# A change to a kernel

A Trainium2 kernel in raw Bass. Each change is traced through the code before it is run; then its result is given, and at the end why.

## The kernel

This version passes the check below.

~~~python
from contextlib import ExitStack
import concourse.bass as bass
from concourse import mybir
from concourse.alu_op_type import AluOpType as ALU
FP32 = mybir.dt.float32
BF16 = mybir.dt.bfloat16
FP16 = mybir.dt.float16
INT32 = mybir.dt.int32
ACT = mybir.ActivationFunctionType
AX = mybir.AxisListType
P = 128
BIG = 1.0e30
LN_EPS = 1e-5
COS_EPS = 1e-4
ROUND_H = 1.5 * 2.0 ** 12
SCALE_L = 2.0 ** 12
SCALE_V = 2.0 ** 8
V_LIMIT = 2.0 ** 6
EXPONENT = 0x7F800000
FP16_MAX = 65504.0
SCALE_QK = 2.0 ** 6
class Chain:
    def __init__(self, engine, semaphore, base=0):
        self.engine, self.semaphore, self.base, self.count = engine, semaphore, base, 0
    def step(self, instruction):
        instruction.then_inc(self.semaphore, 1)
        self.count += 1
        self.engine.wait_ge(self.semaphore, self.base + self.count)
def build_program(nc, a, out):
    x_d, adj_d = a["x"], a["adj"]
    N = x_d.shape[0]
    NT = N // P
    CH = 512
    NCH = N // CH
    TPC = CH // P
    HID = a["L0_ffn_W1"].shape[1]
    KB = HID // P
    NE = a["L0_ffn_Wg"].shape[1]
    HALF = 64
    NGATE = 3
    NRING = 4
    with ExitStack() as ctx:
        def sb(name, shape, dtype=FP32):
            return ctx.enter_context(nc.sbuf_tensor(name, shape, dtype))
        def sem(name):
            return ctx.enter_context(nc.semaphore(name))
        X = sb("X", [P, NT, P])
        FV = sb("FV", [P, NT, P + 2])
        F = FV[:, :, 0:P]
        FT = sb("FT", [P, N + HALF])
        MASK = sb("MASK", [P, NT, N], BF16)
        MASKT = sb("MASKT", [P, NT, N], BF16)
        identity = sb("identity", [P, P])
        identity_b = sb("identity_b", [P, P], BF16)
        ones = sb("ones", [P, P])
        rank = sb("rank", [P, NE])
        WT = sb("WT", [P, 2, P])
        W1 = sb("W1", [P, HID])
        b1 = sb("b1", [P, KB])
        Wg = sb("Wg", [P, KB, NE])
        bg = sb("bg", [P, NE])
        Wfc = sb("Wfc", [P, P])
        w_att = sb("w_att", [P, 2])
        b_att = sb("b_att", [P, 2])
        bfc = sb("bfc", [P, P])
        watt = sb("watt", [P, 2, P])
        batt = sb("batt", [P, 1])
        stats = sb("stats", [P, NT, 6])
        meanvar = sb("meanvar", [P, NT, 2])
        var = sb("var", [P, NT])
        std = sb("std", [P, NT])
        rstd = sb("rstd", [P, NT])
        newton = sb("newton", [P, NT])
        empty = sb("empty", [P, TPC])
        den = sb("den", [P, TPC])
        rden = sb("rden", [P, TPC])
        wrow = sb("wrow", [P, TPC])
        s_src = sb("s_src", [P, NT])
        s_dst = sb("s_dst", [P, NT])
        s_max = sb("s_max", [P, NT])
        s_shift = sb("s_shift", [P, NT])
        lg = sb("lg", [P, NE]); nmx = sb("nmx", [P, 1]); ex = sb("ex", [P, NE]); se = sb("se", [P, 1])
        rs = sb("rs", [P, 1]); pr = sb("pr", [P, NE]); pm = sb("pm", [P, 1]); cand = sb("cand", [P, NE])
        cm = sb("cm", [P, 1]); wsel = sb("wsel", [P, NE])
        WORK = 10752
        work = sb("work", [P, WORK])
        def region(at, words, pattern=None, **sizes):
            view = work[:, at:at + words]
            return view.rearrange(pattern, **sizes) if pattern else view
        QKT = [region(w * N, N).bitcast(FP16).rearrange("p (w n) -> p w n", w=2) for w in range(2)]
        adj_rows = [work[:, 2 * N + s * N:3 * N + s * N].bitcast(INT32) for s in range(2)]
        QK = region(4 * N, 2 * CH, "p (t w d) -> p t w d", t=TPC, w=2)
        Wraw = region(4 * N + 2 * CH, 2 * P, "p (w d) -> p w d", w=2)
        RING = 3 * N + CH
        arg = [FT[:, CH * k:CH * (k + 1)] for k in range(NRING)]
        E = [region(RING + CH * k, CH) for k in range(NRING)]
        HT = [region(0, KB * CH, "p (k n) -> p k n", k=KB),
              FV[:].rearrange("p t d -> p (t d)")[:, 0:KB * CH].rearrange("p (k n) -> p k n", k=KB)]
        Wd = region(N, KB * NE * P, "p (k e c) -> p k e c", k=KB, e=NE)
        YB = region(3 * N, NE * P, "p (e c) -> p e c", e=NE)
        YW = region(3 * N + NE * P, NE * P, "p (e c) -> p e c", e=NE)
        bd = region(3 * N + 2 * NE * P, NE * P, "p (e c) -> p e c", e=NE)
        H2V = region(0, NT * (P + 2), "p (t d) -> p t d", t=NT)
        H2 = H2V[:, :, 0:P]
        s_row = region(NT * (P + 2), N)
        scratch = region(2 * N + HALF, N // 2).bitcast(BF16)
        diag = region(3 * N, CH, "p (t d) -> p t d", t=TPC)
        HH = region(0, N)
        SMALL = N
        c_, hc, sig_i = (region(SMALL + 2 * k, 2) for k in range(3))
        h_low = region(SMALL + 6, 1).bitcast(FP16)
        rounding = region(SMALL + 8, 3)
        h_sums = region(SMALL + 14, 3)
        h_steps = region(SMALL + 18, 4).bitcast(FP16).rearrange("p (q s) -> p q s", q=2)
        Z = region(SMALL + 24, 16, "p (q s) -> p q s", q=2)
        v_max = region(SMALL + 46, 1)
        v_pow = region(SMALL + 47, 1)
        v_inv = region(SMALL + 48, 1)
        result = region(3 * N, N, "p (c t d) -> p c t d", c=NCH, t=TPC)
        mask_words = MASK[:, 0:3, :].rearrange("p t n -> p (t n)").bitcast(FP32)
        U = mask_words[:, 0:NGATE * P].rearrange("p (g d) -> p g d", g=NGATE)
        V = mask_words[:, NGATE * P:2 * NGATE * P].rearrange("p (g d) -> p g d", g=NGATE)
        bias_rows = mask_words[:, 2 * NGATE * P:3 * NGATE * P].rearrange("p (g d) -> p g d", g=NGATE)
        gate_bias = mask_words[0:1, 2 * NGATE * P:3 * NGATE * P].rearrange("p (g d) -> p g d", g=NGATE)
        Vres = mask_words[:, 3 * NGATE * P:4 * NGATE * P].rearrange("p (g d) -> p g d", g=NGATE)
        Vparts = mask_words[:, 4 * NGATE * P:5 * NGATE * P].bitcast(FP16).rearrange("p (g s d) -> p g s d", g=NGATE, s=2)
        VH_AT = 5 * NGATE * P
        Vlow = mask_words[:, VH_AT:VH_AT + NGATE * P // 2].bitcast(FP16).rearrange("p (g d) -> p g d", g=NGATE)
        psum = ctx.enter_context(nc.psum_tensor("psum", [P, 8, CH], FP32))
        def bank(k):
            return psum[:, k, :]
        def heads(c):
            return psum[:, 4 + 2 * (c % 2):6 + 2 * (c % 2), 0:2 * (P + 1)].rearrange("p b (s d) -> p b s d", d=P + 1)
        def bank_rows(k):
            return psum[:, k, :].rearrange("p (t d) -> p t d", d=P)
        x_loaded, wqk_loaded = sem("x_loaded"), sem("wqk_loaded")
        adj_loaded = [sem("adj_loaded_even"), sem("adj_loaded_odd")]
        ffn_loaded, gat_loaded, wd_loaded, rec_loaded = sem("ffn_loaded"), sem("gat_loaded"), sem("wd_loaded"), sem("rec_loaded")
        zeroed, constants = sem("zeroed"), sem("constants")
        dve_chain, norm_chain = sem("dve_chain"), sem("norm_chain")
        g0_stats = sem("g0_stats")
        norm_ready, norm_root = sem("norm_ready"), sem("norm_root")
        var_ready, std_ready = sem("var_ready"), sem("std_ready")
        f_ready = sem("f_ready")
        wt_transposed, wt_copied = sem("wt_transposed"), sem("wt_copied")
        ft_transposed, ft_copied = sem("ft_transposed"), sem("ft_copied")
        qk_ready, qk_squared, qk_scaled = sem("qk_ready"), sem("qk_squared"), sem("qk_scaled")
        qk_transposed, upper_ready, lower_ready = sem("qk_transposed"), sem("upper_ready"), sem("lower_ready")
        mask_rows, mask_transposed = sem("mask_rows"), sem("mask_transposed")
        mask_copied = sem("mask_copied")
        g = []
        for layer in range(2):
            g.append({name: sem(f"g{layer}_{name}") for name in (
                "s_ready", "arg_ready", "e_ready", "e_used", "rows_added", "chain", "diag_ready", "shift_row_ready")})
        ht_ready, ht_gelu = sem("ht_ready"), sem("ht_gelu")
        y_ready, y_taken, lg_ready, ex_ready = sem("y_ready"), sem("y_taken"), sem("lg_ready"), sem("ex_ready")
        x_chain, x_stats = sem("x_chain"), sem("x_stats")
        h2_ready, h2_taken = sem("h2_ready"), sem("h2_taken")
        w_chain, w_ready, scol_ready = sem("w_chain"), sem("w_ready"), sem("scol_ready")
        srow_ready, srow_copied, mask_free = sem("srow_ready"), sem("srow_copied"), sem("mask_free")
        bias_zeroed, rec_start = sem("bias_zeroed"), sem("rec_start")
        i_summed, g_summed, o_summed = sem("i_summed"), sem("g_summed"), sem("o_summed")
        i_ready, g_ready, o_ready, tanh_ready = sem("i_ready"), sem("g_ready"), sem("o_ready"), sem("tanh_ready")
        o_negated, h_ready, low_ready = sem("o_negated"), sem("h_ready"), sem("low_ready")
        state_ready, hc_ready = sem("state_ready"), sem("hc_ready")
        out_transposed, result_ready, stored = sem("out_transposed"), sem("result_ready"), sem("stored")
        block = ctx.enter_context(nc.Block())
        @block.sync
        def _(sp):
            sp.dma_start(X[:], x_d.rearrange("(t p) d -> p t d", p=P)).then_inc(x_loaded, 16)
            for pair, base in (("Wq", 0), ("Wk", 1)):
                sp.dma_start(Wraw[:, base, :], a[f"L0_gnn_{pair}"]).then_inc(wqk_loaded, 16)
            adj_pairs = adj_d.rearrange("(b s p) n -> b s p n", s=2, p=P)
            with sp.Fori(0, NT // 2) as b:
                for s in range(2):
                    sp.wait_ge(mask_rows, 2 * b + s + 1)
                    sp.dma_start(adj_rows[s], adj_pairs[bass.ds(b, 1), s, :, :].rearrange("b p n -> p (b n)")).then_inc(adj_loaded[s], 16)
            sp.wait_ge(g[0]["rows_added"], NCH + 1)
            for k in range(KB):
                sp.dma_start(Wd[:, k, :, :], a["L0_ffn_Wd"][:, k * P:(k + 1) * P, :].rearrange("e p c -> p e c")).then_inc(wd_loaded, 16)
            sp.dma_start(bd, a["L0_ffn_bd"].rearrange("(o e) c -> o e c", o=1).to_broadcast([P, NE, P])).then_inc(wd_loaded, 16)
            sp.wait_ge(bias_zeroed, 1)
            for k, name in enumerate(("i", "c", "o")):
                sp.dma_start(U[:, k, :], a[f"L1_ffn_U_{name}"]).then_inc(rec_loaded, 16)
                sp.dma_start(V[:, k, :], a[f"L1_ffn_V_{name}"]).then_inc(rec_loaded, 16)
                sp.dma_start(gate_bias[:, k, :], a[f"L1_ffn_b_{name}"].rearrange("(o d) -> o d", o=1)).then_inc(rec_loaded, 16)
            out_chunks = out.rearrange("(c t p) d -> c p t d", p=P, t=TPC)
            for c in range(NCH):
                sp.wait_ge(result_ready, c + 1)
                sp.dma_start(out_chunks[c], result[:, c, :, :]).then_inc(stored, 16)
            sp.wait_ge(stored, 16 * NCH)
        @block.gpsimd
        def _(pool):
            pool.memset(identity[:], 1.0).then_inc(zeroed, 1)
            pool.memset(identity_b[:], 1.0).then_inc(zeroed, 1)
            pool.memset(ones[:], 1.0).then_inc(constants, 1)
            for e in range(NE):
                pool.memset(rank[:, e:e + 1], float(NE - e)).then_inc(constants, 1)
            pool.memset(FV[:, :, P:P + 1], 1.0).then_inc(constants, 1)
            pool.wait_ge(zeroed, 2)
            for m in (identity, identity_b):
                pool.affine_select(out=m[:], in_=m[:], compare_op=ALU.is_equal, fill=0.0, base=0,
                                   pattern=[[-1, P]], channel_multiplier=1).then_inc(constants, 1)
        @block.tensor
        def _(pe):
            pe.wait_ge(constants, NE + 4)
            pe.wait_ge(wqk_loaded, 32)
            for w in range(2):
                last = nc.tensor.transpose(bank_rows(0)[:, w, :], Wraw[:, w, :], identity[:])
            last.then_inc(wt_transposed, 1)
            pe.wait_ge(wt_copied, 1)
            def transpose_rows(n, chunks, b0=0):
                for c in chunks:
                    pe.wait_ge(f_ready, n * NCH + c + 1)
                    if c >= 2:
                        pe.wait_ge(ft_copied, n * NCH + c - 1)
                    for t in range(TPC):
                        last = nc.tensor.transpose(bank_rows(b0 + c % 2)[:, t, :], F[:, TPC * c + t, :], identity[:])
                    last.then_inc(ft_transposed, 1)
            transpose_rows(0, range(NCH))
            pe.wait_ge(ft_copied, NCH)
            def transpose_mask(it):
                b0 = 4 * (it % 2)
                pe.wait_ge(mask_rows, it + 3)
                pe.wait_ge(mask_copied, it + 1)
                into = psum[:, b0:b0 + 2, :].rearrange("p b n -> p (b n)").bitcast(BF16)
                for j in range(NT):
                    last = nc.tensor.transpose(
                        into[:, j * P:(j + 1) * P],
                        MASK[:, it, j * P:(j + 1) * P], identity_b[:])
                last.then_inc(mask_transposed, 1)
            for c in range(NCH):
                pe.wait_ge(qk_scaled, c + 1)
                for t in range(TPC):
                    last = nc.tensor.matmul(psum[:, 2 + t // 2, (t % 2) * 2 * P:(t % 2 + 1) * 2 * P],
                                            FT[:, (TPC * c + t) * P:(TPC * c + t + 1) * P],
                                            WT[:].rearrange("p w d -> p (w d)"), start=True, stop=True)
                last.then_inc(qk_ready, 1)
                for it in range(max(c * TPC - 2, 0), c * TPC + 2):
                    transpose_mask(it)
                pe.wait_ge(qk_scaled, c + 2)
                pe.wait_ge(upper_ready, c + 1)
                pe.wait_ge(lower_ready, c + 1)
                for w in range(2):
                    for t in range(TPC):
                        last = nc.tensor.transpose(bank_rows(6 + w)[:, t, :], QK[:, t, w, :], identity[:])
                last.then_inc(qk_transposed, 1)
            transpose_mask(NT - 2)
            transpose_mask(NT - 1)
            pe.wait_ge(upper_ready, NCH + 1)
            pe.wait_ge(lower_ready, NCH + 1)
            pe.wait_ge(mask_copied, NT + 2)
            def attend(s, c, values, ahead):
                for j in range(NT):
                    ahead(j)
                    pe.wait_ge(s["e_ready"], c * NT + j + 1)
                    if j == 0 and c >= 2:
                        pe.wait_ge(s["rows_added"], c)
                    for t in range(TPC):
                        last = nc.tensor.matmul(heads(c)[:, t // 2, t % 2, :], E[j % NRING][:, t * P:(t + 1) * P],
                                                values[:, j, 0:P + 1], start=j == 0 and t % 2 == 0, stop=j == NT - 1,
                                                skip_group_check=True)
                    last.then_inc(s["e_used"], 1)
            s = g[0]
            def score(c, j):
                pe.wait_ge(s["arg_ready"], c * NT + j + 1)
                for q_part, k_part in ((0, 1), (1, 0), (0, 0)):
                    last = nc.tensor.matmul(bank(j % NRING), QKT[q_part][:, 0, j * P:(j + 1) * P],
                                            QKT[k_part][:, 1, bass.ds(c * CH, CH)],
                                            start=q_part < k_part, stop=q_part == k_part)
                last.then_inc(s["s_ready"], 1)
            def scores_ahead(c, last_chunk=False):
                def ahead(j):
                    if j + 2 < NT:
                        score(c, j + 2)
                    elif not last_chunk:
                        score(c + 1, j + 2 - NT)
                return ahead
            score(0, 0)
            score(0, 1)
            for c in range(NCH):
                attend(s, c, FV, scores_ahead(c, last_chunk=c == NCH - 1))
            def hidden(c):
                for k in range(KB):
                    pe.wait_ge(ht_gelu, c * KB + k + 1)
                    nc.tensor.matmul(bank(6 + k % 2), W1[:, k * P:(k + 1) * P], FT[:, c * CH:(c + 1) * CH],
                                     start=True, stop=True).then_inc(ht_ready, 1)
            transpose_rows(1, range(NCH))
            pe.wait_ge(ffn_loaded, 64)
            pe.wait_ge(ft_copied, 2 * NCH)
            hidden(0)
            pe.wait_ge(wd_loaded, 16 * (KB + 1))
            for c in range(NCH):
                for t in range(TPC):
                    pe.wait_ge(y_taken, c * TPC + t + 1)
                    b0 = 3 * (t % 2)
                    for k in range(KB):
                        if t == 0:
                            pe.wait_ge(ht_gelu, c * KB + k + 3)
                        lhsT = HT[c % 2][:, k, t * P:(t + 1) * P]
                        nc.tensor.matmul(bank(b0 + 2)[:, 0:NE], lhsT, Wg[:, k, :], start=k == 0, stop=k == KB - 1)
                        for half in range(2):
                            last = nc.tensor.matmul(
                                bank(b0 + half), lhsT,
                                Wd[:, k, half * NE // 2:(half + 1) * NE // 2, :].rearrange("p e c -> p (e c)"),
                                start=k == 0, stop=k == KB - 1)
                    last.then_inc(y_ready, 1)
                    if t == 1 and c + 1 < NCH:
                        hidden(c + 1)
            pe.wait_ge(y_taken, NT + 2)
            transpose_rows(2, range(2))
            pe.wait_ge(w_ready, 1)
            for c in range(NCH):
                pe.wait_ge(ft_copied, 2 * NCH + c + 1)
                if c >= 2:
                    pe.wait_ge(srow_copied, c - 1)
                nc.tensor.matmul(bank(4 + c % 2), watt[:, 1, :], FT[:, c * CH:(c + 1) * CH],
                                 start=True, stop=True).then_inc(srow_ready, 1)
                if c < 2:
                    transpose_rows(2, (c + 2,))
            for c in range(NCH):
                if c >= 2:
                    pe.wait_ge(h2_taken, c - 1)
                for t in range(TPC):
                    i = TPC * c + t
                    last = nc.tensor.matmul(bank_rows(2 + c % 2)[:, t, :], FT[:, i * P:(i + 1) * P], Wfc[:],
                                            start=True, stop=True)
                last.then_inc(h2_ready, 1)
                for t in range(TPC):
                    i = TPC * c + t
                    last = nc.tensor.matmul(bank(6)[:, 2 * i:2 * i + 2], FT[:, i * P:(i + 1) * P], w_att[:],
                                            start=True, stop=True)
            last.then_inc(scol_ready, 1)
            pe.wait_ge(h2_taken, NCH)
            s = g[1]
            def shift_row(c):
                pe.wait_ge(s["diag_ready"], c + 1)
                nc.tensor.matmul(psum[:, bass.ds(c, 1), :].rearrange("p o n -> p (o n)"), ones[:],
                                 diag.rearrange("p t d -> p (t d)"), start=True, stop=True).then_inc(s["shift_row_ready"], 1)
            def shift_ahead(c):
                def ahead(j):
                    if j == NT - 2 and c + 1 < NCH:
                        shift_row(c + 1)
                return ahead
            shift_row(0)
            for c in range(NCH):
                attend(s, c, H2V, shift_ahead(c))
            def keep_busy(b, times):
                for part in range(times):
                    nc.tensor.matmul(bank(b)[:, HALF:CH], identity_b[:], MASKT[:, part % NGATE, 0:CH - HALF],
                                     start=False, stop=False, skip_group_check=True)
            keep_busy(1, 28)
            transpose_rows(3, range(2), b0=6)
            def gate_biases(k, gate):
                nc.tensor.matmul(bank(NGATE * k + gate)[:, 0:HALF], bias_rows[:, gate, :], ones[:, 0:HALF],
                                 start=True, stop=False, skip_group_check=True)
            def gate_inputs(k, gate, at):
                nc.tensor.matmul(bank(NGATE * k + gate)[:, 0:HALF], U[:, gate, :], FT[:, at:at + HALF],
                                 start=False, stop=False, skip_group_check=True)
            pe.wait_ge(rec_start, 1)
            pe.wait_ge(ft_copied, 3 * NCH + 1)
            for gate in range(NGATE):
                gate_biases(0, gate)
                gate_inputs(0, gate, 0)
            transpose_rows(3, range(2, NCH), b0=6)
            pe.wait_ge(ft_copied, 4 * NCH)
            for t in range(N):
                    k, col, q = t // HALF % 2, t % HALF, t % 2
                    def gate_sum(gate, summed):
                        into = bank(NGATE * k + gate)[:, col:col + 1]
                        for part in range(1, -1, -1):
                            nc.tensor.matmul(into, Vparts[:, gate, part, :], h_steps[:, q, 2:3],
                                             start=False, stop=False, skip_group_check=True)
                        if gate == 0:
                            pe.wait_ge(low_ready, t + 1)
                        nc.tensor.matmul(into, Vlow[:, gate, :], h_low[:, q:q + 1],
                                         start=False, stop=True, skip_group_check=True).then_inc(summed, 1)
                    pe.wait_ge(h_ready, t + 1)
                    gate_sum(0, i_summed)
                    gate_sum(1, g_summed)
                    gate_sum(2, o_summed)
                    keep_busy(NGATE * (1 - k) + 2, NGATE - col % 2 if 56 <= col < 62 else NGATE)
                    if t - col + HALF < N and col in (56, 58, 60):
                        gate_biases(1 - k, (col - 56) // 2)
                    if t - col + HALF < N and col in (57, 59, 61):
                        gate_inputs(1 - k, (col - 56) // 2, t - col + HALF)
            pe.wait_ge(state_ready, 2 * N)
            for c in range(NCH):
                if c >= 2:
                    pe.wait_ge(result_ready, c - 1)
                for t in range(TPC):
                    at = (TPC * c + t) * P
                    last = nc.tensor.transpose(bank_rows(c % 2)[:, t, :], HH[:, at:at + P], identity[:])
                last.then_inc(out_transposed, 1)
        @block.scalar
        def _(act):
            act.dma_start(W1[:], a["L0_ffn_W1"]).then_inc(ffn_loaded, 16)
            act.dma_start(b1[:], a["L0_ffn_b1"].rearrange("(k p) -> p k", p=P),
                          allow_slow_non_contiguous=True).then_inc(ffn_loaded, 16)
            act.dma_start(Wg[:], a["L0_ffn_Wg"].rearrange("(k p) e -> p k e", p=P)).then_inc(ffn_loaded, 16)
            act.dma_start(bg[:], a["L0_ffn_bg"].rearrange("(o e) -> o e", o=1).to_broadcast([P, NE])).then_inc(ffn_loaded, 16)
            act.dma_start(Wfc[:], a["L1_gnn_W_fc"]).then_inc(gat_loaded, 16)
            act.dma_start(bfc[:], a["L1_gnn_b_fc"].rearrange("(o d) -> o d", o=1).to_broadcast([P, P])).then_inc(gat_loaded, 16)
            for w in range(2):
                act.dma_start(watt[:, w, :], a["L1_gnn_w_att"].rearrange("(w o d) -> w o d", w=2, o=1)[w].to_broadcast([P, P])).then_inc(gat_loaded, 16)
            act.dma_start(batt[:], a["L1_gnn_b_att"].rearrange("(o d) -> o d", o=1).to_broadcast([P, 1])).then_inc(gat_loaded, 16)
            roots = [0]
            def root(n):
                roots[0] += 1
                act.wait_ge(var_ready, roots[0])
                nc.scalar.activation(std[:, 0:n], var[:, 0:n], ACT.Sqrt).then_inc(std_ready, 1)
            def copy_ft(n, b0=0):
                for c in range(NCH):
                    act.wait_ge(ft_transposed, n * NCH + c + 1)
                    nc.scalar.copy(FT[:, c * CH:(c + 1) * CH], bank(b0 + c % 2)).then_inc(ft_copied, 1)
            act.wait_ge(wt_transposed, 1)
            nc.scalar.copy(WT[:].rearrange("p w d -> p (w d)"), bank(0)[:, 0:2 * P]).then_inc(wt_copied, 1)
            root(NT)
            copy_ft(0)
            act.sem_inc(mask_copied, 2)
            act.sem_inc(upper_ready, 1)
            def copy_mask(c, m):
                it, b0 = c * TPC + m, 4 * (m % 2)
                act.wait_ge(mask_transposed, it + 1)
                nc.scalar.copy(MASKT[:, :, bass.ds(it * P, P)],
                               psum[:, b0:b0 + 2, :].rearrange("p b n -> p (b n)").bitcast(BF16)
                               .rearrange("p (j i) -> p j i", i=P)).then_inc(mask_copied, 1)
            def norms(c, first):
                act.wait_ge(qk_ready, c + 1)
                act.wait_ge(qk_transposed, c + 1)
                nc.scalar.activation(QK.rearrange("p t w d -> p (t w d)"), psum[:, 2:4, :].rearrange("p b n -> p (b n)"),
                                     ACT.Square).then_inc(qk_squared, 1)
                if not first:
                    copy_mask(c, -2)
                    copy_mask(c, -1)
                act.wait_ge(norm_ready, c + 1)
                nc.scalar.activation(std[:, 0:2 * TPC], var[:, 0:2 * TPC], ACT.Sqrt).then_inc(norm_root, 1)
                copy_mask(c, 0)
                copy_mask(c, 1)
                act.wait_ge(qk_transposed, c + 2)
                nc.scalar.copy(QKT[0][:, :, bass.ds(c * CH, CH)], psum[:, 6:8, :]).then_inc(upper_ready, 1)
            norms(0, True)
            with act.Fori(1, NCH) as c:
                norms(c, False)
            copy_mask(NCH, -2)
            copy_mask(NCH, -1)
            def exps(s, scale):
                for c in range(NCH):
                    for j in range(NT):
                        act.wait_ge(s["arg_ready"], c * NT + j + 1 + NRING)
                        if c * NT + j >= NRING:
                            act.wait_ge(s["e_used"], c * NT + j + 1 - NRING)
                        nc.scalar.activation(E[j % NRING], arg[j % NRING], ACT.Exp, scale=scale).then_inc(s["e_ready"], 1)
            nc.scalar.preload_act_table(ACT.Exp)
            exps(g[0], 1.0 / SCALE_QK ** 2)
            root(NT)
            nc.scalar.preload_act_table(ACT.Gelu)
            act.sem_inc(ht_gelu, 2)
            copy_ft(1)
            act.wait_ge(ffn_loaded, 64)
            def gelus(c):
                nc.scalar.preload_act_table(ACT.Gelu)
                if c >= 2:
                    act.wait_ge(y_ready, (c - 1) * TPC)
                for k in range(KB):
                    act.wait_ge(ht_ready, c * KB + k + 1)
                    nc.scalar.activation(HT[c % 2][:, k, :], bank(6 + k % 2), ACT.Gelu, bias=b1[:, k:k + 1]).then_inc(ht_gelu, 1)
                nc.scalar.preload_act_table(ACT.Exp)
            gelus(0)
            for c in range(NCH):
                for t in range(TPC):
                    if t == 1 and c + 1 < NCH:
                        gelus(c + 1)
                    act.wait_ge(lg_ready, c * TPC + t + 1)
                    nc.scalar.activation(ex[:], lg[:], ACT.Exp, bias=nmx[:], accum_out=se[:]).then_inc(ex_ready, 1)
            root(NT)
            nc.scalar.preload_act_table(ACT.Exp)
            for c in range(NCH):
                act.wait_ge(ft_transposed, 2 * NCH + c + 1)
                nc.scalar.copy(FT[:, c * CH:(c + 1) * CH], bank(c % 2)).then_inc(ft_copied, 1)
                act.wait_ge(srow_ready, c + 1)
                nc.scalar.activation(s_row[:, c * CH:(c + 1) * CH], bank(4 + c % 2), ACT.Identity,
                                     bias=b_att[:, 1:2]).then_inc(srow_copied, 1)
            exps(g[1], 1.0)
            root(NT)
            nc.scalar.preload_act_table(ACT.Sigmoid)
            copy_ft(3, b0=6)
            for t in range(N):
                    k, col, q = t // HALF % 2, t % HALF, slice(t % 2, t % 2 + 1)
                    act.wait_ge(i_summed, t + 1)
                    nc.scalar.activation(sig_i[:, q], bank(NGATE * k)[:, col:col + 1], ACT.Sigmoid, scale=1.0 / SCALE_V).then_inc(i_ready, 1)
                    act.wait_ge(g_summed, t + 1)
                    nc.scalar.activation(bank(6 + t % 2)[:, 0:1], bank(NGATE * k + 1)[:, col:col + 1], ACT.Tanh, scale=1.0 / SCALE_V).then_inc(g_ready, 1)
                    act.wait_ge(o_summed, t + 1)
                    nc.scalar.activation(Z[:, t % 2, 3:8:4], bank(NGATE * k + 2)[:, col:col + 1].to_broadcast([P, 2]),
                                         ACT.Sigmoid, scale=1.0 / SCALE_V).then_inc(o_ready, 1)
                    act.wait_ge(g_ready, t + 1)
                    act.wait_ge(hc_ready, t + 1)
                    nc.scalar.activation(Z[:, t % 2, 0:3:2], bank(6 + t % 2)[:, 0:1].to_broadcast([P, 2]), ACT.Tanh,
                                         bias=hc[:, q], scale=sig_i[:, q]).then_inc(tanh_ready, 1)
        @block.vector
        def _(dve):
            v = nc.vector
            chain = Chain(dve, dve_chain)
            roots = [0]
            def inverse_root(link, n, gain=1.0):
                link.step(v.reciprocal(rstd[:, 0:n], std[:, 0:n]))
                link.step(v.tensor_tensor(newton[:, 0:n], rstd[:, 0:n], rstd[:, 0:n], ALU.mult))
                link.step(v.tensor_tensor(newton[:, 0:n], newton[:, 0:n], var[:, 0:n], ALU.mult))
                link.step(v.tensor_scalar(newton[:, 0:n], newton[:, 0:n], -0.5 * gain, 1.5 * gain, ALU.mult, ALU.add))
                link.step(v.tensor_tensor(rstd[:, 0:n], rstd[:, 0:n], newton[:, 0:n], ALU.mult))
            def statistics(rows):
                for t in rows:
                    last = v.bn_stats(stats[:, t, :], X[:, t, :])
                    if t == rows[-1]:
                        chain.step(last)
            def layernorm(rows):
                statistics(rows)
                for t in range(NT):
                    last = v.bn_aggr(meanvar[:, t, :], stats[:, t, :])
                chain.step(last)
                v.tensor_scalar(var[:], meanvar[:, :, 1], LN_EPS, None, ALU.add).then_inc(var_ready, 1)
                roots[0] += 1
                dve.wait_ge(std_ready, roots[0])
                inverse_root(chain, NT)
                for t in range(NT):
                    last = v.tensor_scalar(F[:, t, :], X[:, t, :], meanvar[:, t, 0:1], rstd[:, t:t + 1],
                                           ALU.subtract, ALU.mult)
                    if t % TPC == TPC - 1:
                        last.then_inc(f_ready, 1)
            def make_mask(c, m):
                dve.wait_ge(adj_loaded[m % 2], 16 * (2 * c + m // 2 + 1))
                v.tensor_scalar(MASK[:, bass.ds(c * TPC + m, 1), :].rearrange("p o n -> p (o n)"), adj_rows[m % 2],
                                0.0, -BIG, ALU.is_le, ALU.mult).then_inc(mask_rows, 1)
            dve.sem_inc(mask_rows, 2)
            dve.wait_ge(x_loaded, 16)
            layernorm(range(NT))
            make_mask(0, 0)
            make_mask(0, 1)
            dve.sem_inc(lower_ready, 1)
            dve.sem_inc(qk_scaled, 1)
            dve.sem_inc(qk_transposed, 1)
            def normalise(c, ahead):
                link = Chain(dve, norm_chain, c * 6)
                dve.wait_ge(qk_squared, c + 1)
                n = 2 * TPC
                link.step(v.tensor_reduce(var[:, 0:n], QK.rearrange("p t w d -> p (t w) d"), AX.X, ALU.add))
                v.tensor_scalar(var[:, 0:n], var[:, 0:n], COS_EPS * COS_EPS, None, ALU.max).then_inc(norm_ready, 1)
                make_mask(c, 2)
                dve.wait_ge(norm_root, c + 1)
                inverse_root(link, n, SCALE_QK)
                v.tensor_tensor(QK.rearrange("p t w d -> p (t w) d"),
                                psum[:, 2:4, :].rearrange("p b (w d) -> p (b w) d", d=P),
                                rstd[:, 0:n].unsqueeze(2).to_broadcast([P, n, P]), ALU.mult).then_inc(qk_scaled, 1)
                make_mask(c, 3)
                dve.wait_ge(upper_ready, c + 2)
                v.tensor_tensor(QKT[1][:, :, bass.ds(c * CH, CH)], psum[:, 6:8, :],
                                QKT[0][:, :, bass.ds(c * CH, CH)], ALU.subtract).then_inc(lower_ready, 1)
                if ahead == 4:
                    make_mask(c, 4)
                    make_mask(c, 5)
            with dve.Fori(0, NCH - 1) as c:
                normalise(c, 4)
            normalise(NCH - 1, 2)
            def attend(s, c, first, mask_score, weigh_sums, add_rows, steps, ahead=lambda c, j: None):
                for j in range(NT):
                    if j >= NRING or not first:
                        dve.wait_ge(s["e_ready"], c * NT + j + 1 - NRING)
                    mask_score(c, j)
                    if not first:
                        if j == 8:
                            weigh_sums(s, c - 1, steps)
                        if j == 9:
                            add_rows(s, c - 1)
                    ahead(c, j)
            def sums_of(c):
                return heads(c)[:, :, :, P]
            def pairs(tile):
                return tile[:].rearrange("p (b s) -> p b s", s=2)
            def tile_of(rows, t):
                return rows[:, bass.ds(t, 1), :].rearrange("p o d -> p (o d)")
            def x_row(c, t):
                return tile_of(X, c * TPC + t)
            def add_output(s, c):
                for t in range(TPC):
                    last = v.scalar_tensor_tensor(x_row(c, t), heads(c)[:, t // 2, t % 2, 0:P], rden[:, t:t + 1],
                                                  x_row(c, t), ALU.mult, ALU.add)
                last.then_inc(s["rows_added"], 1)
            def open_graph(s):
                dve.sem_inc(s["arg_ready"], NRING)
                dve.sem_inc(s["rows_added"], 1)
            def close_graph(s, weigh_sums, steps):
                weigh_sums(s, NCH - 1, steps)
                add_output(s, NCH - 1)
                dve.wait_ge(s["rows_added"], NCH + 1)
            s = g[0]
            open_graph(s)
            def mask_score_0(c, j):
                dve.wait_ge(s["s_ready"], c * NT + j + 1)
                v.scalar_tensor_tensor(arg[j % NRING], bank(j % NRING), -SCALE_QK ** 2,
                                       MASKT[:, j:j + 1, bass.ds(c * CH, CH)].rearrange("p o n -> p (o n)"),
                                       ALU.add, ALU.min).then_inc(s["arg_ready"], 1)
            def weigh_sums_0(s, c, steps):
                link = Chain(dve, s["chain"], c * steps)
                dve.wait_ge(s["e_used"], (c + 1) * NT)
                link.step(v.tensor_scalar(pairs(empty), sums_of(c), 0.0, None, ALU.is_equal))
                link.step(v.tensor_tensor(pairs(den), sums_of(c), pairs(empty), ALU.add))
                link.step(v.reciprocal(rden[:], den[:]))
                link.step(v.tensor_scalar(wrow[:], empty[:], 0.5, 0.5, ALU.mult, ALU.add))
                link.step(v.tensor_scalar(rden[:], rden[:], 0.5, None, ALU.mult))
                for t in range(TPC):
                    last = v.scalar_tensor_tensor(x_row(c, t), F[:, c * TPC + t, :],
                                                  wrow[:, t:t + 1], x_row(c, t), ALU.mult, ALU.add)
                link.step(last)
                assert link.count == steps
            def statistics_0(c, j):
                if c >= 1 and j == 10:
                    link = Chain(dve, g0_stats, c - 1)
                    dve.wait_ge(s["rows_added"], c + 1)
                    for t in range(TPC):
                        last = v.bn_stats(tile_of(stats, c * TPC + t - TPC), tile_of(X, c * TPC + t - TPC))
                    link.step(last)
            for c in range(NCH):
                attend(s, c, c == 0, mask_score_0, weigh_sums_0, add_output, 6, statistics_0)
            close_graph(s, weigh_sums_0, 6)
            layernorm(range(NT - TPC, NT))
            dve.sem_inc(y_taken, 2)
            dve.wait_ge(gat_loaded, 80)
            link = Chain(dve, w_chain)
            for w in range(2):
                link.step(v.tensor_tensor_reduce(YB[:, 0, :], Wfc[:], watt[:, w, :], 1.0, 0.0, ALU.mult, ALU.add,
                                                 w_att[:, w:w + 1]))
                link.step(v.tensor_tensor_reduce(YB[:, 0, :], bfc[:], watt[:, w, :], 1.0, 0.0, ALU.mult, ALU.add,
                                                 b_att[:, w:w + 1]))
            v.tensor_copy(watt[:, 1, :], w_att[:, 1:2].to_broadcast([P, P])).then_inc(w_ready, 1)
            dve.wait_ge(ffn_loaded, 64)
            dve.wait_ge(wd_loaded, 16 * (KB + 1))
            with dve.Fori(0, NCH) as c:
                for t in range(TPC):
                    b0 = 3 * (t % 2)
                    link = Chain(dve, x_chain, (c * TPC + t) * 10)
                    dve.wait_ge(y_ready, c * TPC + t + 1)
                    link.step(v.tensor_tensor(lg[:], bank(b0 + 2)[:, 0:NE], bg[:], ALU.add))
                    v.tensor_reduce(nmx[:], lg[:], AX.X, ALU.max, negate=True).then_inc(lg_ready, 1)
                    link.step(v.tensor_tensor(YB, psum[:, b0:b0 + 2, :].rearrange("p b (e c) -> p (b e) c", c=P), bd, ALU.add))
                    dve.wait_ge(ex_ready, c * TPC + t + 1)
                    link.step(v.reciprocal(rs[:], se[:]))
                    link.step(v.tensor_scalar(pr[:], ex[:], rs[:], None, ALU.mult))
                    link.step(v.tensor_reduce(pm[:], pr[:], AX.X, ALU.max))
                    link.step(v.scalar_tensor_tensor(cand[:], pr[:], pm[:], rank[:], ALU.is_equal, ALU.mult))
                    link.step(v.tensor_reduce(cm[:], cand[:], AX.X, ALU.max))
                    link.step(v.scalar_tensor_tensor(wsel[:], cand[:], cm[:], pr[:], ALU.is_equal, ALU.mult))
                    link.step(v.tensor_tensor(YW, YB, wsel[:].unsqueeze(2).to_broadcast([P, NE, P]), ALU.mult))
                    link.step(v.tensor_reduce(YB[:, 0, :], YW.rearrange("p e c -> p c e"), AX.X, ALU.add))
                    row = X[:, bass.ds(c * TPC + t, 1), :].rearrange("p o d -> p (o d)")
                    v.tensor_tensor(row, row, YB[:, 0, :], ALU.add).then_inc(y_taken, 1)
                    dve.wait_ge(y_taken, c * TPC + t + 3)
                    v.bn_stats(tile_of(stats, c * TPC + t), row).then_inc(x_stats, 1)
            dve.wait_ge(y_taken, NT + 2)
            dve.wait_ge(x_stats, NT)
            layernorm(())
            for c in range(NCH):
                dve.wait_ge(h2_ready, c + 1)
                if c == 0:
                    v.memset(H2V[:, :, P:P + 1], 1.0)
                v.tensor_tensor(H2[:, c * TPC:(c + 1) * TPC, :], bank_rows(2 + c % 2),
                                bfc[:].unsqueeze(1).to_broadcast([P, TPC, P]), ALU.add).then_inc(h2_taken, 1)
            dve.wait_ge(scol_ready, 1)
            s_cols = bank(6)[:, 0:2 * NT].rearrange("p (t w) -> p w t", w=2)
            chain.step(v.tensor_scalar(s_dst[:], s_cols[:, 1, :], b_att[:, 1:2], None, ALU.add))
            chain.step(v.tensor_scalar(s_src[:], s_cols[:, 0, :], b_att[:, 0:1], batt[:], ALU.add, ALU.add))
            dve.wait_ge(srow_copied, NCH)
            def largest(t):
                if t >= 1:
                    dve.wait_ge(mask_free, t)
                v.tensor_tensor_reduce(scratch, s_row, MASK[:, t, :], 1.0, -3.0e38, ALU.add, ALU.max,
                                       s_max[:, t:t + 1]).then_inc(mask_free, 1)
            def shifts(c):
                here = slice(c * TPC, (c + 1) * TPC)
                dve.wait_ge(mask_free, (c + 1) * TPC)
                chain.step(v.tensor_tensor(s_max[:, here], s_max[:, here], s_src[:, here], ALU.add))
                chain.step(v.tensor_tensor(s_shift[:, here], s_src[:, here], s_max[:, here], ALU.subtract))
                if c >= 1:
                    dve.wait_ge(s["shift_row_ready"], c)
                v.tensor_tensor(diag, identity[:].unsqueeze(1).to_broadcast([P, TPC, P]),
                                s_shift[:, here].unsqueeze(2).to_broadcast([P, TPC, P]),
                                ALU.mult).then_inc(s["diag_ready"], 1)
            def shifts_ahead(c, j):
                if c + 1 < NCH and j in (2, 5, 9, 11):
                    largest((c + 1) * TPC + (2, 5, 9, 11).index(j))
                if c + 1 < NCH and j == 12:
                    shifts(c + 1)
                if c + 2 == NCH and j == 13:
                    dve.wait_ge(mask_free, NT)
                    v.memset(bias_rows, 0.0).then_inc(bias_zeroed, 1)
                if c >= 1 and j == 13:
                    dve.wait_ge(s["rows_added"], c + 1)
                    statistics(range((c - 1) * TPC, c * TPC))
            s = g[1]
            open_graph(s)
            for t in range(TPC):
                largest(t)
            shifts(0)
            def mask_score_1(c, j):
                if j == 0:
                    dve.wait_ge(s["shift_row_ready"], c + 1)
                v.scalar_tensor_tensor(arg[j % NRING], bank(c), s_dst[:, j:j + 1], MASKT[:, j, c * CH:(c + 1) * CH],
                                       ALU.add, ALU.add).then_inc(s["arg_ready"], 1)
            def weigh_sums_1(s, c, steps):
                link = Chain(dve, s["chain"], c * steps)
                dve.wait_ge(s["e_used"], (c + 1) * NT)
                link.step(v.reciprocal(pairs(rden), sums_of(c)))
            for c in range(NCH):
                attend(s, c, c == 0, mask_score_1, weigh_sums_1, add_output, 1, shifts_ahead)
            dve.wait_ge(rec_loaded, 16 * 3 * NGATE)
            chain.step(v.tensor_reduce(v_max, V.rearrange("p g d -> p (g d)"), AX.X, ALU.max, apply_absolute_value=True))
            chain.step(v.tensor_scalar(v_max, v_max, 1.0 / V_LIMIT, 1.0, ALU.mult, ALU.max))
            chain.step(v.tensor_scalar(v_pow.bitcast(INT32), v_max.bitcast(INT32), EXPONENT, None, ALU.bitwise_and))
            chain.step(v.reciprocal(v_inv, v_pow))
            chain.step(v.tensor_scalar(Vres, V, v_inv, SCALE_V, ALU.mult, ALU.mult))
            chain.step(v.tensor_copy(Vparts[:, :, 0, :], Vres))
            chain.step(v.tensor_tensor(Vres, Vres, Vparts[:, :, 0, :], ALU.subtract))
            chain.step(v.tensor_copy(Vparts[:, :, 1, :], Vres))
            chain.step(v.tensor_scalar(Vres, V, SCALE_V / SCALE_L, FP16_MAX, ALU.mult, ALU.min))
            chain.step(v.tensor_scalar(Vlow, Vres, -FP16_MAX, None, ALU.max))
            chain.step(v.tensor_scalar(gate_bias, gate_bias, SCALE_V, None, ALU.mult))
            v.tensor_scalar(U, U, SCALE_V, None, ALU.mult).then_inc(rec_start, 1)
            close_graph(s, weigh_sums_1, 1)
            layernorm(range(NT - TPC, NT))
            for part, value in ((Z[:, :, 1:2], ROUND_H), (Z[:, :, 6:7], 1.0),
                                (rounding, 0.0)):
                chain.step(v.memset(part, value))
            chain.step(v.memset(rounding[:, 1:2], ROUND_H))
            chain.step(v.tensor_scalar(rounding[:, 2:3], v_pow, -ROUND_H, None, ALU.mult))
            chain.step(v.tensor_copy(Z[:, :, 4:5], v_pow.unsqueeze(1).to_broadcast([P, 2, 1])))
            v.memset(hc[:, 0:1], 0.0).then_inc(hc_ready, 1)
            v.memset(h_steps[:, 0, 2:3], 0.0).then_inc(h_ready, 1)
            v.memset(h_low[:, 0:1], 0.0).then_inc(low_ready, 1)
            for t in range(N):
                z, q, r = Z[:, t % 2, :], slice(t % 2, t % 2 + 1), slice(1 - t % 2, 2 - t % 2)
                h = HH[:, t:t + 1]
                dve.wait_ge(o_ready, t + 1)
                v.tensor_scalar(z[:, 5:6], z[:, 3:4], -1.0, None, ALU.mult).then_inc(o_negated, 1)
                dve.wait_ge(tanh_ready, t + 1)
                v.tensor_tensor_scan(h_steps[:, 1 - t % 2, 0:3], z[:, 2:5], rounding, 1.0,
                                     ALU.mult, ALU.add).then_inc(h_ready, 1)
                dve.wait_ge(o_negated, t + 1)
                with nc.allow_low_precision(reason="summed in float32; the remainder goes to TensorE in fp16, as h's rounded part does"):
                    v.tensor_tensor_reduce(h_sums, z[:, 0:3], z[:, 5:8], SCALE_L, -ROUND_H * SCALE_L,
                                           ALU.mult, ALU.add, h_low[:, r]).then_inc(low_ready, 1)
                v.tensor_tensor(h, z[:, 2:3], z[:, 3:4], ALU.mult).then_inc(state_ready, 1)
                dve.wait_ge(hc_ready, t + 1)
                v.scalar_tensor_tensor(c_[:, q], bank(6 + t % 2)[:, 0:1], sig_i[:, q], hc[:, q],
                                       ALU.mult, ALU.add).then_inc(state_ready, 1)
                dve.wait_ge(state_ready, 2 * t + 2)
                v.tensor_tensor(hc[:, r], h, c_[:, q], ALU.mult).then_inc(hc_ready, 1)
            for c in range(NCH):
                dve.wait_ge(out_transposed, c + 1)
                v.tensor_tensor(result[:, c, :, :], bank_rows(c % 2), X[:, c * TPC:(c + 1) * TPC, :], ALU.add).then_inc(result_ready, 1)
_INS = ['x', 'adj', 'L0_gnn_Wq', 'L0_gnn_Wk', 'L0_ffn_W1', 'L0_ffn_b1', 'L0_ffn_Wg', 'L0_ffn_bg', 'L0_ffn_Wd',
        'L0_ffn_bd', 'L1_gnn_W_fc', 'L1_gnn_b_fc', 'L1_gnn_w_att', 'L1_gnn_b_att',
        'L1_ffn_U_i', 'L1_ffn_V_i', 'L1_ffn_b_i', 'L1_ffn_U_c', 'L1_ffn_V_c', 'L1_ffn_b_c',
        'L1_ffn_U_o', 'L1_ffn_V_o', 'L1_ffn_b_o']
def kernel(**inputs):
    import numpy as _np
    import concourse.bacc as _bacc
    from concourse import mybir as _mybir
    from concourse.bass_utils import run_bass_kernel_spmd as _run
    nc = _bacc.Bacc("TRN2", target_bir_lowering=False, num_devices=1)
    arrays, args = {}, {}
    for name in _INS:
        a = _np.ascontiguousarray(inputs[name])
        if a.ndim == 0:
            a = a.reshape(1)
        arrays[f"in_{name}_dram"] = a
        args[name] = nc.dram_tensor(f"in_{name}_dram", a.shape, _mybir.dt.from_np(a.dtype), kind="ExternalInput").ap()
    out = nc.dram_tensor("out_0_dram", inputs['x'].shape, _mybir.dt.float32, kind="ExternalOutput").ap()
    build_program(nc, args, out)
    r = _run(nc, [arrays], core_ids=[0])
    return r.results[0]["out_0_dram"]
~~~

## The check

Each version is built for the chip and then run in the instruction-level simulator with its race detector on. The run must end, and the outputs must be finite and agree with the reference within bounds. A version can fail by a data race, a semaphore race, a deadlock, NaN or inf, wrong values, a read of memory that it has not written, or a refusal by the build. The simulator fills memory that was never written with NaN and refuses most reads of bytes that still belong to an earlier tile. The race detector takes semaphore waits and drains, with what follows from them, as order. Queue order serves between TensorE's matmuls and transposes, except in the row-tile case below; on another engine it does not order a compute instruction's write after an earlier compute instruction's read, whatever the distance. It also counts as data races, when nothing orders them, two engines on one PSUM bank and 32-partition quadrant, reads included; two matmuls from different row tiles of one tiling mode into one bank and quadrant; and two Pool instructions in which different Q7 cores both read or both write the same 16 partitions, the cores being counted from each operand's start partition. A wait on an engine's compute instruction covers its earlier compute instructions. Most reads of SBUF or PSUM bytes last written under another tensor's name are refused, padding included.

## Change 1, to the kernel above

~~~diff
--- before.py
+++ after.py
@@ -39,6 +39,8 @@
     HALF = 64
     NGATE = 3
     NRING = 4
+    POOLED = 2
+    ONDVE = N // P * (NRING - 1) // NRING
     with ExitStack() as ctx:
         def sb(name, shape, dtype=FP32):
             return ctx.enter_context(nc.sbuf_tensor(name, shape, dtype))
@@ -159,6 +161,7 @@
         w_chain, w_ready, scol_ready = sem("w_chain"), sem("w_ready"), sem("scol_ready")
         srow_ready, srow_copied, mask_free = sem("srow_ready"), sem("srow_copied"), sem("mask_free")
         bias_zeroed, rec_start = sem("bias_zeroed"), sem("rec_start")
+        moved_ready, pool_ready = sem("moved_ready"), sem("pool_ready")
         i_summed, g_summed, o_summed = sem("i_summed"), sem("g_summed"), sem("o_summed")
         i_ready, g_ready, o_ready, tanh_ready = sem("i_ready"), sem("g_ready"), sem("o_ready"), sem("tanh_ready")
         o_negated, h_ready, low_ready = sem("o_negated"), sem("h_ready"), sem("low_ready")
@@ -201,6 +204,12 @@
             for m in (identity, identity_b):
                 pool.affine_select(out=m[:], in_=m[:], compare_op=ALU.is_equal, fill=0.0, base=0,
                                    pattern=[[-1, P]], channel_multiplier=1).then_inc(constants, 1)
+            for c in range(NCH):
+                for j in range(POOLED, NT, NRING):
+                    done = (c * NT + j) // NRING
+                    pool.wait_ge(moved_ready, done + 1)
+                    pool.tensor_tensor(arg[POOLED], arg[POOLED], MASKT[:, j, c * CH:(c + 1) * CH],
+                                       ALU.add).then_inc(pool_ready, 1)
         @block.tensor
         def _(pe):
             pe.wait_ge(constants, NE + 4)
@@ -335,8 +344,9 @@
             s = g[1]
             def shift_row(c):
                 pe.wait_ge(s["diag_ready"], c + 1)
-                nc.tensor.matmul(psum[:, bass.ds(c, 1), :].rearrange("p o n -> p (o n)"), ones[:],
-                                 diag.rearrange("p t d -> p (t d)"), start=True, stop=True).then_inc(s["shift_row_ready"], 1)
+                for b in (c % 2, 2 + c % 2):
+                    nc.tensor.matmul(bank(b), ones[:], diag.rearrange("p t d -> p (t d)"),
+                                     start=True, stop=True).then_inc(s["shift_row_ready"], 1)
             def shift_ahead(c):
                 def ahead(j):
                     if j == NT - 2 and c + 1 < NCH:
@@ -481,7 +491,23 @@
                 act.wait_ge(srow_ready, c + 1)
                 nc.scalar.activation(s_row[:, c * CH:(c + 1) * CH], bank(4 + c % 2), ACT.Identity,
                                      bias=b_att[:, 1:2]).then_inc(srow_copied, 1)
-            exps(g[1], 1.0)
+            s = g[1]
+            def moved(c, j):
+                if c * NT + j >= NRING:
+                    act.wait_ge(s["e_ready"], c * NT + j + 1 - NRING)
+                act.wait_ge(s["shift_row_ready"], 2 * c + 2)
+                nc.scalar.activation(arg[POOLED], bank(2 + c % 2), ACT.Identity, bias=s_dst[:, j:j + 1]).then_inc(moved_ready, 1)
+            for c in range(NCH):
+                for j in range(NT):
+                    if j % NRING == 0:
+                        moved(c, j + POOLED)
+                    if j % NRING == POOLED:
+                        act.wait_ge(pool_ready, (c * NT + j) // NRING + 1)
+                    else:
+                        act.wait_ge(s["arg_ready"], NRING + c * ONDVE + j - (j + NRING - 1 - POOLED) // NRING + 1)
+                    if c * NT + j >= NRING:
+                        act.wait_ge(s["e_used"], c * NT + j + 1 - NRING)
+                    nc.scalar.activation(E[j % NRING], arg[j % NRING], ACT.Exp).then_inc(s["e_ready"], 1)
             root(NT)
             nc.scalar.preload_act_table(ACT.Sigmoid)
             copy_ft(3, b0=6)
@@ -562,11 +588,12 @@
             with dve.Fori(0, NCH - 1) as c:
                 normalise(c, 4)
             normalise(NCH - 1, 2)
-            def attend(s, c, first, mask_score, weigh_sums, add_rows, steps, ahead=lambda c, j: None):
+            def attend(s, c, first, mask_score, weigh_sums, add_rows, steps, ahead=lambda c, j: None, elsewhere=None):
                 for j in range(NT):
-                    if j >= NRING or not first:
-                        dve.wait_ge(s["e_ready"], c * NT + j + 1 - NRING)
-                    mask_score(c, j)
+                    if j % NRING != elsewhere:
+                        if j >= NRING or not first:
+                            dve.wait_ge(s["e_ready"], c * NT + j + 1 - NRING)
+                        mask_score(c, j)
                     if not first:
                         if j == 8:
                             weigh_sums(s, c - 1, steps)
@@ -681,7 +708,7 @@
                 chain.step(v.tensor_tensor(s_max[:, here], s_max[:, here], s_src[:, here], ALU.add))
                 chain.step(v.tensor_tensor(s_shift[:, here], s_src[:, here], s_max[:, here], ALU.subtract))
                 if c >= 1:
-                    dve.wait_ge(s["shift_row_ready"], c)
+                    dve.wait_ge(s["shift_row_ready"], 2 * c)
                 v.tensor_tensor(diag, identity[:].unsqueeze(1).to_broadcast([P, TPC, P]),
                                 s_shift[:, here].unsqueeze(2).to_broadcast([P, TPC, P]),
                                 ALU.mult).then_inc(s["diag_ready"], 1)
@@ -703,15 +730,15 @@
             shifts(0)
             def mask_score_1(c, j):
                 if j == 0:
-                    dve.wait_ge(s["shift_row_ready"], c + 1)
-                v.scalar_tensor_tensor(arg[j % NRING], bank(c), s_dst[:, j:j + 1], MASKT[:, j, c * CH:(c + 1) * CH],
+                    dve.wait_ge(s["shift_row_ready"], 2 * c + 1)
+                v.scalar_tensor_tensor(arg[j % NRING], bank(c % 2), s_dst[:, j:j + 1], MASKT[:, j, c * CH:(c + 1) * CH],
                                        ALU.add, ALU.add).then_inc(s["arg_ready"], 1)
             def weigh_sums_1(s, c, steps):
                 link = Chain(dve, s["chain"], c * steps)
                 dve.wait_ge(s["e_used"], (c + 1) * NT)
                 link.step(v.reciprocal(pairs(rden), sums_of(c)))
             for c in range(NCH):
-                attend(s, c, c == 0, mask_score_1, weigh_sums_1, add_output, 1, shifts_ahead)
+                attend(s, c, c == 0, mask_score_1, weigh_sums_1, add_output, 1, shifts_ahead, POOLED)
             dve.wait_ge(rec_loaded, 16 * 3 * NGATE)
             chain.step(v.tensor_reduce(v_max, V.rearrange("p g d -> p (g d)"), AX.X, ALU.max, apply_absolute_value=True))
             chain.step(v.tensor_scalar(v_max, v_max, 1.0 / V_LIMIT, 1.0, ALU.mult, ALU.max))
~~~

### Trace

**Step 1. The hunks.**
- H1: constants `POOLED = 2` and `ONDVE = N // P * 3 // 4`.
- H2: new semaphores `moved_ready` and `pool_ready`.
- H3: Pool loop, in-place add `arg[2] += MASKT[:, j, chunk c]` for j = 2, 6, 10, 14; waits on `moved_ready`, increments `pool_ready`.
- H4: `shift_row(c)` writes banks `c % 2` and `2 + c % 2` instead of bank c; two increments of `shift_row_ready`.
- H5: ScalarE layer-1 loop; `moved` reads `bank(2 + c % 2)` and `s_dst`, writes `arg[2]`; new wait counts before each Exp.
- H6: DVE `attend` skips j with `j % 4 == elsewhere`.
- H7: `shifts` waits `shift_row_ready >= 2c`.
- H8: `mask_score_1` waits `2c + 1` and reads `bank(c % 2)`; `attend` is called with POOLED.

**Step 2. Sizes.** The shapes are not printed. `transpose_rows(2, (c + 2,))` for c < 2 after `range(2)` gives NCH = 4, so N = 2048, NT = 16, TPC = 4, ONDVE = 12. Two semaphores are added and no SBUF.

**Step 3. Operand legality.** Pool touches `arg[2] = FT[:, 1024:1536]` (fp32) and `MASKT` (bf16), both SBUF and both starting at partition 0, so no PSUM operand is involved and each core keeps its own partitions. The Trainium skill ("GPSIMD Engine Reference") states that the ordinary elementwise path computes in fp32; on mixed input dtypes for Pool it does not say. ScalarE's Identity from PSUM with a `[P, 1]` bias is an allowed memory pair.

**Step 4. The `arg_ready` count (H5, H6).** The base is 4 from `open_graph`. DVE produces j = 0, 1, 3, 4, 5, 7, …
- c=0, j=0: 4+0−0+1 = 5, the first DVE result.
- j=1: (1+1)//4 = 0, giving 6.
- j=3: 4//4 = 1, giving 7, the third result.
- j=4: 8.
- j=15: 16//4 = 4, giving 16 = 4+12.
- c=3, j=15: 52 = 4+48.

The counts match DVE's production.

**Step 5. The `arg[2]` ring.** `moved(c, j+2)` is issued at ScalarE step j. For global g = 16c + j + 2 ≥ 4 it waits `e_ready >= g − 3`, which is the completion of Exp g−4, the last reader of `arg[2]`. For g=6 that is 3, Exp 2, already issued. Exp g−4 waited `pool_ready`, so Pool's earlier write is covered too.

Pool waits `done + 1`: g=2 needs 1, g=6 needs 2, g=62 needs 16, each the matching `moved`. Exp at g=2 waits `pool_ready >= 1`, and at g=62 waits 16. Consecutive Pool adds are chained through `pool_ready`, `e_ready` and `moved_ready`.

For the first `moved(0,2)`, TensorE's earlier reads of FT precede `shift_row(0)`, and a wait on that matmul covers them. ScalarE's own earlier FT copy is covered through `ft_copied`, which TensorE waited on. The ring closes.

**Step 6. First reads.** `s_dst` is written by `chain.step` on DVE before `shifts(0)`. `diag_ready >= 1` follows, then `shift_row_ready >= 2`, which `moved` waits for. `MASKT` was finished before `pe.wait_ge(mask_copied, NT + 2)`, and Pool inherits that through `moved_ready`. Later, `copy_ft(3)` rewrites FT after `var_ready` and the TensorE chain back to the last Exp, before which the Exp at g=62 waited `pool_ready >= 16`. All of these are ordered.

**Step 7. First use of banks 0 to 3.** `shift_row(0)` now writes banks 0 and 2. Bank 2 was read by DVE's H2 adds, covered by `pe.wait_ge(h2_taken, NCH)`. Banks 0 and 1 were read by the FT copies, covered by the wait on `ft_copied` for 2·NCH + 4. `shift_row(1)` writes banks 1 and 3 under the same waits. H7's `2c` covers both reads of `diag` before it is rewritten. H8's `2c + 1` is the first matmul, the one into bank `c % 2`.

**Step 8. Bank reuse, ScalarE side.** `shift_row(2)` writes bank 2, which ScalarE last read at `moved(0,14)`. It is issued in `attend(1)` at `ahead(14)`, after TensorE waited `e_ready >= 16+13+1 = 30`. Exp 29 comes later on ScalarE than `moved(0,14)`, and a wait on a compute instruction covers that engine's earlier compute instructions. For `shift_row(3)` into bank 3, `moved(1,14)` is covered by `e_ready >= 46`. Concurrent ScalarE reads are on the other parity: `moved(1,14)` reads bank 3 while bank 2 is written.

**Step 9. Bank reuse, DVE side.** `shift_row(2)` also writes bank 0, last read by `mask_score_1(0,15)`. It waits `diag_ready >= 3`, raised by `shifts(2)` at DVE c=1, j=12, later than every chunk-0 read. `shift_row(3)` into bank 1 waits `diag_ready >= 4`, raised at c=2, j=12. DVE reads bank `c % 2` while ScalarE reads `2 + c % 2`, so the two readers never share a bank.

**Step 10. After the graph.** Does `keep_busy(1, 28)` collide with the new reader of bank 1? It follows `attend(3)` on TensorE and writes `bank(1)[:, 64:512]` with no wait of its own. Formerly chunk 3 read bank 3; now it reads bank 3 % 2 = 1. The last DVE read is `mask_score_1(3,15)`; j=15 has 15 % 4 = 3, so it runs on DVE and raises `arg_ready` to 52. Exp 63 waits 52, and TensorE waits `e_ready >= 64` at j=15 before its last matmuls. `keep_busy` comes after that wait, so the collision is excluded. The `gate_biases` writes into banks 0 to 2 come later still, and bank 3's last read, `moved(3,14)`, precedes Exp 63.

**Step 11. Skipped waits and deadlock.** H6 drops only the `e_ready` wait guarding slot 2, which DVE no longer writes. `weigh_sums` (j=8), `add_rows` (j=9) and `ahead` remain outside the skip.

At the chunk edge, `moved(c+1, 2)` is issued after Exp (c,15) and needs `shift_row(c+1)`. That needs `e_ready` up to (c,13) and `diag_ready >= c+2`. DVE reaches j=12 after `e_ready` for (c,8), and `shifts(c+1)` needs `shift_row_ready >= 2c+2`, already raised. Exp (c,14) needs `e_used` of (c,10) and Exp (c,15) needs that of (c,11), both before `ahead(14)`. No cycle forms.

At the start, `moved(0,2)` needs `shift_row(0)`, which depends on `srow_copied`, issued earlier on ScalarE.

**Step 12. Semaphores and values.** Each new or recounted semaphore has a single incrementing engine, so every wait value has one meaning. `shift_row_ready` ends at 8. Both banks receive the same `ones.T @ diag` with `start=True`. The pooled path computes (shift + s_dst) + mask, the same order as `scalar_tensor_tensor(add, add)`. Masked entries are −1e30, which stays finite, and Exp's default scale replaces the explicit 1.0.

**Step 13. Weighing.** No unordered access, ambiguous wait or cycle was found. The riskiest new accesses are TensorE's writes into reused banks. `keep_busy` into bank 1 is closed by `pe.wait_ge(s["e_ready"], c * NT + j + 1)` at 64. `shift_row(2)` into banks 0 and 2 is closed by `pe.wait_ge(s["diag_ready"], c + 1)` and `e_ready >= 30`. The remaining uncertainty is whether the build accepts the fp32 and bf16 Pool add. The forecast is that the version passes.

Verdict before the run: it passes the check (chance of passing: 82 in 100).

### Result

The version passed the check. It also gave the right result on a Trainium2 chip.

## Why change 1 passed

A near version failed with a data race:

~~~text
PsumBankConflict: PSUM bank conflict (core 0): Activation READ(psum) and the earlier DVE READ(psum) both use PSUM bank 0, partitions 0-31, and nothing orders them: the earlier instruction is DVE instruction #554 and engine Activation is only synchronized with DVE instructions through #549.
[cut]
~~~

From that version to this one:

~~~diff
--- before.py
+++ after.py
@@ -345,6 +345,7 @@
             def shift_row(c):
                 pe.wait_ge(s["diag_ready"], c + 1)
-                nc.tensor.matmul(psum[:, bass.ds(c, 1), :].rearrange("p o n -> p (o n)"), ones[:],
-                                 diag.rearrange("p t d -> p (t d)"), start=True, stop=True).then_inc(s["shift_row_ready"], 1)
+                for b in (c % 2, 2 + c % 2):
+                    nc.tensor.matmul(bank(b), ones[:], diag.rearrange("p t d -> p (t d)"),
+                                     start=True, stop=True).then_inc(s["shift_row_ready"], 1)
             def shift_ahead(c):
                 def ahead(j):
@@ -495,6 +496,6 @@
                 if c * NT + j >= NRING:
                     act.wait_ge(s["e_ready"], c * NT + j + 1 - NRING)
-                act.wait_ge(s["shift_row_ready"], c + 1)
-                nc.scalar.activation(arg[POOLED], bank(c), ACT.Identity, bias=s_dst[:, j:j + 1]).then_inc(moved_ready, 1)
+                act.wait_ge(s["shift_row_ready"], 2 * c + 2)
+                nc.scalar.activation(arg[POOLED], bank(2 + c % 2), ACT.Identity, bias=s_dst[:, j:j + 1]).then_inc(moved_ready, 1)
             for c in range(NCH):
                 for j in range(NT):
@@ -708,5 +709,5 @@
                 chain.step(v.tensor_tensor(s_shift[:, here], s_src[:, here], s_max[:, here], ALU.subtract))
                 if c >= 1:
-                    dve.wait_ge(s["shift_row_ready"], c)
+                    dve.wait_ge(s["shift_row_ready"], 2 * c)
                 v.tensor_tensor(diag, identity[:].unsqueeze(1).to_broadcast([P, TPC, P]),
                                 s_shift[:, here].unsqueeze(2).to_broadcast([P, TPC, P]),
@@ -730,6 +731,6 @@
             def mask_score_1(c, j):
                 if j == 0:
-                    dve.wait_ge(s["shift_row_ready"], c + 1)
-                v.scalar_tensor_tensor(arg[j % NRING], bank(c), s_dst[:, j:j + 1], MASKT[:, j, c * CH:(c + 1) * CH],
+                    dve.wait_ge(s["shift_row_ready"], 2 * c + 1)
+                v.scalar_tensor_tensor(arg[j % NRING], bank(c % 2), s_dst[:, j:j + 1], MASKT[:, j, c * CH:(c + 1) * CH],
                                        ALU.add, ALU.add).then_inc(s["arg_ready"], 1)
             def weigh_sums_1(s, c, steps):
~~~

The riskiest place is the shift row in PSUM, which now has two readers: VectorE in `mask_score_1` and ScalarE in `moved`. In the near version both read `bank(c)` after the same `shift_row_ready >= c + 1`, and nothing ordered one read against the other. Its message names an Activation read and an earlier DVE read of bank 0, partitions 0-31. These are likely a `moved` and a `mask_score_1` of chunk 0, where `bank(c)` is bank 0.

The deciding rule comes from the Trainium skill, "PSUM — Partial Sum Buffer": two engines on one bank and quadrant at once collide, read against read included, and readers can get wrong data. The message agrees. The original kernel was safe because VectorE was the only reader.

The line `for b in (c % 2, 2 + c % 2):` writes the row twice. VectorE reads `bank(c % 2)` after `2 * c + 1`, and ScalarE reads `bank(2 + c % 2)` after `2 * c + 2`.

The banks are now reused every second chunk. `pe.wait_ge(s["diag_ready"], c + 1)` orders `shift_row(2)` after VectorE's chunk-0 reads, because `shifts(2)` is issued after them. TensorE's earlier wait for `e_ready >= 30` covers ScalarE's chunk-0 reads of bank 2. The `2 * c` in `shifts` keeps `diag` until both matmuls have read it.

The trace in hindsight. One sentence is false, and harmless: step 8 says that `moved(1,14)` reads bank 3 while bank 2 is written. ScalarE issues `moved(1,14)` at j=12, before Exp 29, so the wait for `e_ready >= 30` puts it before `shift_row(2)`, and the two do not overlap. The other steps hold.

Step 9 decided it: "the two readers never share a bank" closes the fault that the near version showed. Steps 8, 9 and 10 closed the bank reuse, through `e_ready` at 30, 46 and 64 and `diag_ready` at 3 and 4.

Step 2 inferred NCH = 4, N = 2048 and NT = 16 from `transpose_rows(2, (c + 2,))`, since the shapes are not printed.

The doubt left in steps 3 and 13, the fp32 plus bf16 add on Pool, is settled: the build accepted it and the chip run gave the right result.

To carry over. When part of a PSUM-reading loop moves from VectorE to ScalarE, check that the two engines never read the same bank and quadrant unordered, even if both only read. If a second copy forces banks to be reused, trace each new matmul's waits back to the last read by each engine.
